# A change to a kernel

A Trainium2 kernel in Tile. Each change is traced through the code before it is run; then its result is given, and at the end why.

## The inputs

The reference program's inputs, by name, type and shape:

~~~text
x: float32 [8192, 32]
src: int32 [262144]
dst: int32 [262144]
edge_attr_32: float32 [262144, 32]
edge_attr_4: float32 [262144, 4]
edge_type_64: int32 [262144]
edge_weight: float32 [262144]
L0_gnn_weight: float32 [64, 32, 32]
L3_gnn_W1: float32 [32, 64]
L3_gnn_b1: float32 [64]
L3_gnn_W2: float32 [64, 256]
L3_gnn_b2: float32 [256]
L3_gnn_si_w0: float32 [8, 8]
L3_gnn_si_w1: float32 [8, 8]
~~~

## The kernel

This version passes the check below. Parts that the changes do not touch are left out, as marked.

~~~python
from contextlib import ExitStack
import numpy as np
import concourse.bacc as bacc
import concourse.bass as bass
import concourse.tile as tile
from concourse import mybir
from concourse._compat import with_exitstack
from concourse.bass_utils import run_bass_kernel_spmd
from concourse.masks import make_identity
FP = mybir.dt.float32
BF = mybir.dt.bfloat16
I32 = mybir.dt.int32
AF = mybir.ActivationFunctionType
OP = mybir.AluOpType
AX = mybir.AxisListType
PSUM = bass.MemoryType.PSUM
DRAM = bass.MemoryType.DRAM
P = 128
N = 8192
E = 262144
D = 32
R = 64
NB = N // P
EPS = 1e-5
ALPHA = 0.25
C110 = 1.0 / np.sqrt(3.0)
SI = 1.0 / np.sqrt(8.0)
TT = E // P
GT = 8
GG = TT // GT
WS = N // GG
WT = 32
LC = 8
NC = E // P
TG = 4
GE = TG * P
NPAD = NB * GE
NSLOT = E + NPAD
NG = NSLOT // GE
SG = 8
NSG = NG // SG
ST = SG * TG
NT = NSLOT // P
W = 40
BC = 16
CH = 64
CC = 512
NCC = P * D // CC
def ready(c):
    return min(GG, 4 * (LC * (c + 1) - 1) + 5)
def made_by(g):
    return min(CB, max(0, (g - 8 + 1) * CB // SP1))
RATE = lambda g: 1.5
# ... lines 54 to 86 left out
class Flow:
    def __init__(self, tc, engine, name):
        self.e, self.n, self.seen = engine, 0, {}
        self.sem = tc.alloc_semaphore(f"{name}_done")
    def after(self, *marks):
        for sem, n in filter(None, marks):
            if self.seen.get(id(sem), 0) < n:
                self.e.wait_ge(sem, n)
                self.seen[id(sem)] = n
        return self.e
    def mark(self, ins):
        ins.then_inc(self.sem, 1)
        self.n += 1
        self.seen_self = self.n
        return (self.sem, self.n)
class Landing:
    def __init__(self, tc, name):
        self.sem, self.n = tc.alloc_semaphore(name), 0
    def add(self, ins):
        ins.then_inc(self.sem, 16)
        self.n += 16
        return (self.sem, self.n)
    def mark(self):
        return (self.sem, self.n)
MS = 64
RG = 4
NU = N // 8
CB = 256
WB = 4
AW = 41200
NQ1 = 8
NC1 = 32
SP1 = GG - 8 - 4
U8 = mybir.dt.uint8
@with_exitstack
def in_order(ctx: ExitStack, tc, x, a, w0, w1, b1, w2, si, keep):
    nc = tc.nc
    dram = ctx.enter_context(tc.tile_pool(name="fdram", bufs=1, space=DRAM))
    const = ctx.enter_context(tc.tile_pool(name="fconst", bufs=1))
    pool = ctx.enter_context(tc.tile_pool(name="fps", bufs=1, space=PSUM))
    m = {}
    m["ytab"] = dram.tile([N * R, D], FP, name="fytab")
    m["xtab"] = dram.tile([N, D], FP, name="fxtab")
    m["hist"] = dram.tile([GG + 4, 8, 16], FP, name="fhist")
    for k in range(2):
        m[f"amat{k}"] = dram.tile([NC1 // 2, NQ1, P * 2048 + 2304], FP, name=f"famat{k}")
    m["cmat"] = dram.tile([CB, P, 2048], U8, name="fcmat")
    def sb(name, shape, dt=FP):
        m[name] = const.tile(shape, dt, name="f_" + name)
# ... lines 136 to 140 left out
    sb("iota_s", [P, P])
    sb("iota_b", [P, 16], BF)
    sb("pair", [P, P, 2], BF)
    sb("stack", [P, D])
    sb("upper", [P, P])
    sb("small", [P, 8])
    sb("lnf", [P, 3, LC * D])
    sb("lns", [P, 4, LC])
    sb("arena", [P, AW])
    m["bank"] = pool.tile([P, 8, 512], FP, name="bank")
    res = keep.tile([P, NB, D], FP, name="x_a")
    m["x_a"] = res
    bad = keep.tile([1, 1], I32, name="bad")
    with tc.tile_critical():
        raw_layers(tc, x, a, w0, w1, b1, w2, si, m, bad)
    return res, bad
def raw_layers(tc, x, a, w0, w1, b1, w2, si, m, bad):
    nc = tc.nc
    PE, V, A, G, S = (Flow(tc, e, n) for e, n in ((nc.tensor, "pe"), (nc.vector, "dve"), (nc.scalar, "act"),
                                                  (nc.gpsimd, "pool"), (nc.sync, "sp")))
    bank, arena = m["bank"], m["arena"]
    x_a, x_b, src, row, rel = (m[k] for k in ("x_a", "x_b", "src", "row", "rel"))
    ident, shift, stack, small = (m[k] for k in ("ident", "shift", "stack", "small"))
# ... lines 164 to 166 left out
    class Carve:
        def __init__(self, at=0):
            self.at = at
        def __call__(self, *shape, dt=FP, parts=P):
            n = int(np.prod(shape))
            words = n // {BF: 2, U8: 4}.get(dt, 1)
            v = arena[:parts, self.at:self.at + words]
            if dt != FP:
                v = v.bitcast(dt)
            self.at += words
            assert self.at <= AW, self.at
            if len(shape) == 2:
                v = v.rearrange("p (a b) -> p a b", b=shape[1])
            elif len(shape) == 3:
                v = v.rearrange("p (a b c) -> p a b c", b=shape[1], c=shape[2])
            elif len(shape) == 4:
                v = v.rearrange("p (a b c d) -> p a b c d", b=shape[1], c=shape[2], d=shape[3])
            return v
    def load(q, sem, dest, source):
        return Landing(tc, sem).add(q.e.dma_start(dest, source))
    def now(f):
        return (f.sem, f.n)
    def own(f, ins):
        mk = f.mark(ins)
        f.after(mk)
        return mk
    cut = Carve()
    meta_l = cut(P, 32, dt=BF)
    meta_k = cut(P, 32, dt=BF)
    meta_w = cut(P, 32)
    oh_l = cut(2, 8, P, 2, dt=BF)
    oh_k = cut(2, 8, 4 * 64, 2, dt=BF).rearrange("p b k (w s) r -> p b k w s r", s=64)
    w_p = cut(3, WB * 16, dt=BF)
    w_r = cut(2, WB * 16)
    st_c = cut(2, 4, 2, 256, dt=U8)
    sums1 = cut(2, 256)
    assert cut.at <= 16384
    slot1 = [arena[:, 16384 + 2048 * k:16384 + 2048 * (k + 1)] for k in range(8)]
    cut = Carve(16384)
    st_a = cut(2, 8, 4 * 64).rearrange("p b z (q h w) -> p b z q h w", q=4, h=2)
    cut = Carve(20992)
    rel_b = cut(TT, dt=BF)
    xr = cut(2, GT * D)
    cut = Carve(16384 + 6 * 2048)
    xg = cut(4, WT, D)
    oh = cut(4, GT // 2, P, 2, dt=BF)
    xp = cut(4, GT, 3, D, dt=BF)
    win = cut(64, D)
    y1 = cut(NB, D)
# ... lines 216 to 222 left out
    cut = Carve()
    oh_lo = cut(16 * GT, 16, 16, dt=BF)
    oh_hi = [cut(8 * GT, 16, 8, dt=BF)]
    dg = cut
    dg4, pre, idx, idx2 = dg(4, 64), dg(2, 64), dg(64, dt=I32), dg(64, dt=I32)
    NY = 5
    ys = cut(NY, 4, 512)
    w0_s = cut(R * D)
    xT = cut(NB // 4, P)
    oh_hi.append(cut(8 * GT, 16, 8, dt=BF))
    mask = cut(16, 16)
    c16 = cut(16, 16)
# ... lines 235 to 237 left out
    digits = x_b.rearrange("p d f -> p (d f)")
    hi_b = digits[:, 0:TT // 2].bitcast(BF)
    lo_b = digits[:, TT // 2:TT].bitcast(BF)
    iota = bank[:, 7, 0:P]
    iota2 = bank[:, 7, 0:P].bitcast(BF).rearrange("p (c r) -> p c r", r=2)
    w_ps = bank[:, 7, P:P + 3 * WB * 8]
    wv_ = w_ps.bitcast(BF).rearrange("p (c n) -> p c n", c=3)
    x_ps = bank[:, 7, 2 * P:2 * P + GT * D]
    dsti = rel.bitcast(I32)
# ... lines 247 to 268 left out
    own(G, G.e.affine_select(out=mask, in_=mask, compare_op=OP.is_ge, fill=0.0, base=0,
                             pattern=[[0, 16], [-8, 16]], channel_multiplier=1))
# ... lines 271 to 288 left out
    def beginnings():
# ... lines 290 to 345 left out
        f = 0
        while k < 64:
            V.e.tensor_copy(pre[:, 1 - f, 0:k], pre[:, f, 0:k])
            own(V, V.e.tensor_add(pre[:, 1 - f, k:], pre[:, f, k:], pre[:, f, 0:64 - k]))
# ... lines 350 to 352 left out
        PE.after(vm, g3, cm)
        pm = PE.mark(PE.e.matmul(bank[:, 6, 0:1], upper, pre[:, f, 63:64], start=True, stop=True))
        V.after(pm)
        own(V, V.e.tensor_copy(small[:, 7:8], bank[:, 6, 0:1]))
        own(V, V.e.tensor_scalar(idx, pre[:, 1 - f, :], small[:, 7:8], None, op0=OP.add))
# ... lines 358 to 363 left out
        for k in range(64):
            if k % 4 == 0 and k:
                for _ in range(2 if k < 48 else 1):
                    yield
                G.after(now(PE))
# ... lines 369 to 372 left out
        V.e.tensor_reduce(ok[:, 0:1], rel, AX.X, OP.max)
        own(V, V.e.tensor_reduce(ok[:, 1:2], rel, AX.X, OP.min))
        own(V, V.e.tensor_scalar(ok[:, 0:1], ok[:, 0:1], float(P - 1), None, op0=OP.is_gt))
        own(V, V.e.tensor_scalar(ok[:, 1:2], ok[:, 1:2], 0.0, ok[:, 0:1], op0=OP.is_lt, op1=OP.max))
# ... lines 377 to 381 left out
        PE.after(om)
        pm = PE.mark(PE.e.matmul(bank[0:1, 6, 8:9], ok[:, 3:4], small[:, 1:2], start=True, stop=True))
        V.after(pm)
        own(V, V.e.tensor_copy(bad, bank[0:1, 6, 8:9]))
    def indirect(dest, table, ix):
        return G.e.indirect_dma_start(out=dest, out_offset=None, in_=table,
                                      in_offset=bass.IndirectOffsetOnAxis(ap=ix, axis=0))
    PE.after(x_in, w_in, g1, g3)
# ... lines 390 to 394 left out
    for j in range(NB // 4):
        for c in range(4):
# ... lines 397 to 400 left out
            for h in range(2):
# ... lines 402 to 404 left out
                for q in (2 * h, 2 * h + 1):
                    ins = PE.e.matmul(bank[:, 2 * b + q % 2, :], xT[q * D:(q + 1) * D, j, :],
                                      w0_s[q * D:(q + 1) * D, c * 512:(c + 1) * 512], start=True, stop=True)
                pm = PE.mark(ins)
                Q = A if busy or h == 0 else V
                Q.after(pm, ld.mark() if ld.n else None)
                o, yp = ys[:, u, 2 * h:2 * h + 2, :], bank[:, 2 * b:2 * b + 2, :]
                freed[b] = Q.mark(Q.e.tensor_copy(o, yp) if Q is V else Q.e.activation(o, yp, AF.Copy))
            S.after(freed[(n - 2) % 3], freed[b])
            ld.add(S.e.dma_start(ytab[j * 4 * P * R:(j + 1) * 4 * P * R, :].rearrange(
# ... lines 415 to 418 left out
    TP = 8
    g_ld = [[Landing(tc, f"gath{k}_{n}") for n in range(WT // TP)] for k in range(4)]
    LAG = 2
# ... lines 422 to 424 left out
    def gathers(table, ix, s, t0=0, n=WT):
# ... lines 426 to 428 left out
        for t in range(t0, t0 + n):
            ld = g_ld[k][t // TP]
            if t % TP == 0:
                G.after(taken[k][t // TP])
                if len(under_way) >= LAG:
                    G.after(under_way[-LAG])
            indirect(xg[:, k, t, :], table[:, :], ix[:, s * WT + t:s * WT + t + 1]).then_inc(ld.sem, 16)
            ld.n += 16
            if t % TP == TP - 1:
                under_way.append(ld.mark())
        return k, under_way[-(WT // TP):]
    lnf, lns = m["lnf"], m["lns"]
    x_st = Landing(tc, "st_x")
    ln_last = [None]
    def normalize(l, c, acc, pm, x_in, x_out, x3=None, more=None):
        ds = slice(c * LC, (c + 1) * LC)
        y, yc, sq = (lnf[:, k].rearrange("p (d f) -> p d f", f=D) for k in range(3))
        V.after(pm, ln_last[0])
        read = own(V, V.e.tensor_add(y, acc.rearrange("p (d f) -> p d f", f=D), x_in[:, ds, :]))
        if more is not None:
            own(V, V.e.tensor_add(y, y, more[:, ds, :]))
        own(V, V.e.tensor_reduce(lns[:, 0], y, AX.X, OP.add))
        own(V, V.e.tensor_scalar(lns[:, 1], lns[:, 0], 1.0 / D, None, op0=OP.mult))
        vm = V.mark(V.e.tensor_sub(yc, y, lns[:, 1, :, None].to_broadcast([P, LC, D])))
        A.after(vm)
        V.after(A.mark(A.e.activation(sq, yc, AF.Square)))
# ... lines 455 to 457 left out
        xo = x_out[:, ds, :]
        ln_last[0] = V.mark(V.e.tensor_tensor(xo, yc, lns[:, 3, :, None].to_broadcast([P, LC, D]), op=OP.mult))
        if x3 is not None:
            r1, r2 = y, sq
            V.after(ln_last[0])
            own(V, V.e.tensor_copy(x3[:, ds, 0:D], xo))
            own(V, V.e.tensor_sub(r1, xo, x3[:, ds, 0:D]))
            own(V, V.e.tensor_copy(x3[:, ds, D:2 * D], r1))
            own(V, V.e.tensor_sub(r2, r1, x3[:, ds, D:2 * D]))
            ln_last[0] = V.mark(V.e.tensor_copy(x3[:, ds, 2 * D:], r2))
        if l == 2:
            S.after(ln_last[0])
            x_st.add(S.e.dma_start(xtab.rearrange("(d p) f -> p d f", p=P)[:, ds, :], xo))
        return read
    def windows(c, acc, free):
        d0 = c * LC
        todo = []
        for j in [0, 1, 2, 3, -2, -1, 4]:
            lo, hi = 0, LC
            while 4 * (d0 + lo) + j < 0:
                lo += 1
            while 4 * (d0 + hi - 1) + j >= GG:
                hi -= 1
            if lo < hi:
                todo.append((j, lo, hi))
        nw = win.shape[1] // 4
        wv = win.rearrange("p (d j) f -> p d j f", j=4)
        PE.after(*free)
        pieces = []
        for j, lo, hi in todo:
            g0 = (4 * (d0 + lo) + j) // 4 % nw
            cutat = lo + min(hi - lo, nw - g0)
            pieces.append((j, lo, cutat, g0))
            if cutat < hi:
                pieces.append((j, cutat, hi, 0))
        for n, (j, lo, hi, g0) in enumerate(pieces):
            ins = PE.e.matmul(acc[:, lo * D:hi * D].rearrange("p (d f) -> p d f", f=D),
                              shift[:, P - WS * j:2 * P - WS * j], wv[:, g0:g0 + hi - lo, j % 4, :],
                              start=(n == 0), stop=(n == len(pieces) - 1))
        return PE.mark(ins)
    def pairs(o, c, v):
        n = v.shape[-1] // 2
        return V.e.tensor_tensor(o, iota2[:, None, 0:c].to_broadcast([P, n, c, 2]),
                                 v.rearrange("p (n r) -> p n r", r=2)[:, :, None, :].to_broadcast([P, n, c, 2]),
                                 op=OP.is_equal)
    def one_hot(o, t, n):
        return V.e.tensor_tensor(o, iota[:, None, :].to_broadcast([P, n, P]),
                                 rel[:, t:t + n, None].to_broadcast([P, n, P]), op=OP.is_equal)
    def slots():
# ... lines 507 to 519 left out
        PE.after(vm)
        free = [None] * 4
        n = 0
        for f, dest in ((0, meta_l), (1, meta_k), (2, meta_w)):
            for k4 in range(8):
                b = n % 4
                n += 1
                PE.after(free[b])
                for k in range(4):
                    kp = 4 * k4 + k
                    ins = PE.e.transpose(bank[:, 3 + b, k * P:(k + 1) * P],
                                         rg[:, 2 * kp:2 * kp + 2, :, f].rearrange("p h s -> p (h s)"), ident)
                pm = PE.mark(ins)
                A.after(pm)
                free[b] = A.mark(A.e.activation(dest[:, :, 4 * k4:4 * k4 + 4].rearrange("p n k -> p k n"),
                                                bank[:, 3 + b, :].rearrange("p (k n) -> p k n", n=P), AF.Copy))
        return now(A)
    oh_used = [None, None]
    pair_free = [None, None]
# ... lines 539 to 541 left out
    def matrices(i):
# ... lines 543 to 565 left out
        for q in range(4):
# ... lines 567 to 570 left out
            for j in range(4):
                for h in range(2):
# ... lines 573 to 578 left out
                    ins = PE.e.matmul(o[:, 1], lo_, hi_[:, 3], start=False, stop=True)
            pm = PE.mark(ins)
            A.after(pm, st_ld[b].mark() if q == 0 and st_ld[b].n else None)
            A.e.activation(st_c[:, b, q], two[:, :, 0:256], AF.Copy)
            pair_free[u] = am = A.mark(A.e.activation(
                st_a[:, b, :, q].rearrange("p z h w -> p h z w"),
                two[:, :, 256:512].rearrange("p h (z w) -> p h z w", w=32), AF.Copy))
        oh_used[b] = pm
        S.after(am)
        st_ld[b].add(S.e.dma_start(amat[i // 128][i // 8 % 16, :, 0:P * 2048].rearrange("z (p w) -> p z w", w=2048)[:, :, 256 * (i % 8):256 * (i % 8 + 1)],
                                   st_a[:, b].rearrange("p z q h w -> p z (q h w)")))
        stored[i] = st_ld[b].add(S.e.dma_start(cmat[i], st_c[:, b].rearrange("p u h c -> p (u h c)")))
    order1 = plan()
    first_of = {}
    for n, (_, c, z, f, l) in enumerate(order1):
        first_of.setdefault(c, n)
    n_in = len(order1)
    got = [max([z + 1 for _, c, z, _, _ in order1 if c == k], default=0) for k in range(NC1)]
    late = [(c, z) for c in range(NC1) for z in range(got[c], NQ1)]
    items = [(c, z) for _, c, z, _, _ in order1] + late
    m_ld = [Landing(tc, f"ld_m{k}") for k in range(8)]
    land1, used1, loaded = {}, {}, [0]
    acc_free = [None]
    sums1_free = [None, None]
    turns = [0]
    turned = []
    added = []
    normed = {}
    def slot_of(n):
        r = n - n_in
        if r < 3:
            return 3 + n % 3, n - 3
        order = [3 + (n_in + k) % 3 for k in range(3)] + [0, 1, 2, 6, 7]
        return order[r % 8], (n - 8 if r >= 8 else None)
    def load1(n, *more):
        c, z = items[n]
        k, before = slot_of(n)
        S.after(stored[8 * c + 6], stored[8 * c + 7], used1.get(before), *more)
        land1[n] = m_ld[k].add(S.e.dma_start(slot1[k], amat[c // 16][c % 16, z, 0:P * 2048].rearrange("(p w) -> p w", w=2048)))
    def pump():
        while loaded[0] < len(items) and loaded[0] < n_in + 3:
            n = loaded[0]
            c, z = items[n]
            if made < 8 * (c + 1) or (n >= 3 and n - 3 not in used1):
                break
            load1(n)
            loaded[0] += 1
    def products(n, acc, first, last):
        c, z = items[n]
        k = slot_of(n)[0]
        PE.after(land1[n], normed[z])
        mv = slot1[k].rearrange("p (u h s j) -> p s u h j", h=2, s=8, j=4)
        for s in range(8):
            q = s % 4
            ins = PE.e.matmul(acc[q * D:(q + 1) * D, :].rearrange("p (u h j) -> p u h j", h=2, j=4),
                              x_b[:, 8 * z + s, :], mv[:, s], start=(first and s < 4), stop=(last and s >= 4),
                              tile_position=(0, q * D))
        used1[n] = pm = PE.mark(ins)
        return pm
    def take(dest, acc, pm, *free):
        A.after(pm, *free)
        return A.mark(A.e.activation(dest.rearrange("p (u j h) -> p u h j", h=2, j=4),
                                     acc.rearrange("p (u h j) -> p u h j", h=2, j=4), AF.Copy))
    def turn_back():
        while turned:
            c, k, am = turned.pop(0)
            PE.after(am)
            for d in range(2):
                ins = PE.e.matmul(bank[:, 6, 256 + d * D:256 + (d + 1) * D], sums1[:, k, d * P:(d + 1) * P], stack,
                                  start=True, stop=True)
            sums1_free[k] = tm = PE.mark(ins)
            added.append((c, tm))
    def add_up():
        while added:
            c, tm = added.pop(0)
            V.after(tm)
            o, v = y1[:, 2 * c:2 * c + 2, :], bank[:, 6, 256:256 + 2 * D].rearrange("p (d f) -> p d f", f=D)
            acc_free[0] = own(V, V.e.tensor_copy(o, v) if c not in begun1 else V.e.tensor_add(o, v, o))
            begun1.add(c)
    begun1 = set()
    def layer1(g):
        while order1 and order1[0][0] == g:
            _, c, z, first, last = order1.pop(0)
            n = n_in - len(order1) - 1
            PE.after(acc_free[0])
            pm = products(n, bank[:, 6, 0:256], first, last)
            pump()
            if last:
                k = turns[0] % 2
                turns[0] += 1
                turned.append((c, k, take(sums1[:, k], bank[:, 6, 0:256], pm, sums1_free[k])))
        pump()
    NS = TT // WT
    NO = 4
# ... lines 673 to 678 left out
    FIRST = 8
# ... lines 680 to 682 left out
    AHEAD = 12
# ... lines 684 to 687 left out
    def fetch_rows(g, h, let):
        if g < GG:
            G.after(let)
            gathers(ytab, row, g * GT // WT, g * GT % WT + h * GT // 2, GT // 2)
            if h == 1:
                landed[g] = under_way[-1]
    def parts(g):
# ... lines 695 to 706 left out
        prev_parts[0] = V.mark(V.e.tensor_tensor(part[2], tf(r), tf(x_ps), op=OP.subtract))
        return prev_parts[0]
    def bank_out(n):
        V.after(sums_of[per * n + per - 1])
        agg_free[n % 2] = vm = V.mark(V.e.tensor_reduce(
            win[:, per * n % 64:per * n % 64 + per, :], bank[:, n % 2, 0:per * 3 * D].rearrange("p (g c f) -> p g f c", c=3, f=D),
            AX.X, OP.add))
        return vm
    prev_parts = [None]
    for g in range(AHEAD):
        for h in range(2):
            fetch_rows(g, h, None)
    for g in range(GG + 2):
        if g >= 2 and (g - 2) % per == per - 1:
            vm = bank_out((g - 2) // per)
            while done < NB // LC and ready(done) <= g - 1:
                acc = bank[:, (g - 2) // per % 2, 0:LC * D]
                agg_free[(g - 2) // per % 2] = vm = normalize(0, done, acc, windows(done, acc, (vm,)), x_a, x_b)
                normed[done] = ln_last[0]
                done += 1
        if g >= GG:
# ... lines 728 to 734 left out
        if c == 0:
            PE.after(agg_free[bk])
        for t in range(GT):
            ins = PE.e.matmul(bank[:, bk, 3 * c * D:3 * (c + 1) * D], oh[:, h, t // 2, :, t % 2],
                              xp[:, g % 4, t].rearrange("p c f -> p (c f)"), start=(t == 0), stop=(t == GT - 1))
        oh_free[h] = sums_of[g] = PE.mark(ins)
        turn_back()
        fetch_rows(g + AHEAD, 0, sums_of[g])
        if g >= FIRST:
            upto = min(CB, (g - FIRST + 1) * CB // SP1)
            while made < upto:
                matrices(made)
                made += 1
        add_up()
        fetch_rows(g + AHEAD, 1, now(PE))
        layer1(g)
    cut = Carve(32768)
    x3 = cut(NB, 3 * D, dt=BF)
    sums = cut(2, 512)
    TOP = cut.at
    si_s, sis = cut(P), cut(P)
    zx = cut(2, P)
    assert cut.at <= end0 - NB * D
    z = row.bitcast(FP).rearrange("p (d f) -> p d f", f=D)
    end = (now(PE), now(V), now(A), stored[CB - 2], stored[CB - 1])
    V.after(now(PE), now(A))
    A.after(now(PE), now(V))
    turn_back()
    add_up()
    for c in range(NC1):
        if c not in begun1:
            V.e.memset(y1[:, 2 * c:2 * c + 2, :], 0.0)
    cast = {}
    c_ld = [Landing(tc, f"ld_cm{k}") for k in range(2)]
    land = {}
    u8 = [arena[:, 8192 * k:8192 * (k + 1)].bitcast(U8) for k in range(2)]
    ring = [arena[:, 16384 + 4096 * k:16384 + 4096 * (k + 1)].bitcast(BF) for k in range(4)]
    def bring(c):
        if c < 16:
            S.after(*(cast[c - 2][-1] if c >= 2 else end))
            land[32 + c] = c_ld[c % 2].add(S.e.dma_start(u8[c % 2].rearrange("p (i w) -> p i w", w=2048),
                                                         cmat[16 * c:16 * (c + 1)].rearrange("i p w -> p i w")))
    while loaded[0] < min(len(items), n_in + 8):
        load1(loaded[0], *end)
        loaded[0] += 1
    PE.after(ln_last[0], acc_free[0])
    sum_bank = [None, None]
    sum_free = [None, None]
    out_free = [None, None]
    pend = None
    outs = [0]
    zm = V.mark(V.e.memset(si_s, 0.0))
    S.after(zm)
    si_ld = Landing(tc, "ld_si")
    for q in range(4):
        si_in = si_ld.add(S.e.dma_start(si_s[q * D:(q + 1) * D, q * D:(q + 1) * D], si))
    zf = [None, None]
    own_part = [None]
    zx_in = {}
    def self_part(j):
        xv = x_b[:, 4 * j:4 * j + 4, :].rearrange("p d f -> p (d f)")
        u = j % 2
        if j == 0:
            V.after(si_in)
            own_part[0] = V.mark(V.e.tensor_scalar(sis, si_s, float(SI), None, op0=OP.mult))
        PE.after(ln_last[0], zf[u], own_part[0])
        tm = PE.mark(PE.e.transpose(bank[:, 4 + u, 0:P], xv, ident))
        A.after(tm)
        zx_in[j] = A.mark(A.e.activation(zx[:, u], bank[:, 4 + u, 0:P], AF.Copy))
    def self_rest(j):
        xv = x_b[:, 4 * j:4 * j + 4, :].rearrange("p d f -> p (d f)")
        u = j % 2
        PE.after(zx_in[j], zf[1 - u])
        V.after(PE.mark(PE.e.matmul(bank[:, 6, 0:P], zx[:, u], sis, start=True, stop=True)))
        zf[u] = V.mark(V.e.tensor_add(z[:, 4 * j:4 * j + 4, :].rearrange("p d f -> p (d f)"), bank[:, 6, 0:P], xv))
    def turn(l, c, n, am):
        nb = 2 if l == 1 else 4
        kk = 128 if l == 1 else 96
        o = outs[0] % 2
        d0 = c * nb % LC
        PE.after(am, out_free[o] if d0 == 0 else None)
        for d in range(nb):
            ins = PE.e.matmul(bank[:, 2 + o, (d0 + d) * D:(d0 + d + 1) * D], sums[0:kk, n % 2, d * P:(d + 1) * P],
                              stack[0:kk, :], start=True, stop=True)
        sum_free[n % 2] = pm = PE.mark(ins)
        if d0 + nb == LC:
            out_free[o] = normalize(l, c * nb // LC, bank[:, 2 + o, 0:LC * D], pm, x_b if l == 1 else x_a,
                                    x_a if l == 1 else x_b, x3 if l == 1 else None,
                                    y1 if l == 1 else None)
            outs[0] += 1
    ring_free = [None] * 4
    SHARE = (0, 48, 104, 128)
    def widen(c):
        if c >= 16:
            return
        cast[c] = []
        v = u8[c % 2].rearrange("p (u r) -> p u r", r=256)
        for k in range(4):
            o = ring[k].rearrange("p (u r) -> p u r", r=64)
            ms = []
            for e, F in enumerate((V, A, G)):
                us = slice(SHARE[e], SHARE[e + 1])
                F.after(land[32 + c], ring_free[k])
                src_, dst_ = v[:, us, 64 * k:64 * (k + 1)], o[:, us, :]
                ms.append(F.mark(F.e.activation(dst_, src_, AF.Copy) if F is A else F.e.tensor_copy(dst_, src_)))
            cast[c].append(ms)
    n = n_in
    for c in range(NC1):
        b = c % 2
        PE.after(sum_bank[b])
        for e in range(got[c], NQ1):
            pm = products(n, bank[:, b, 0:256], e == got[c], e == NQ1 - 1)
            if n + 8 < len(items):
                load1(n + 8)
            n += 1
        sum_bank[b] = am = take(sums[:, b, 0:256], bank[:, b, 0:256], pm, sum_free[b])
        if pend:
            turn(*pend)
        pend = (1, c, c, am)
    bring(0)
    bring(1)
    turn(*pend)
    for k in range(4):
        ring_free[k] = pm
    widen(0)
    PE.after(ln_last[0])
    lag = []
    self_todo, self_open = [], []
    for c in range(16):
        n = 32 + c
        b = n % 2
        if len(lag) > 1:
            c0 = lag[0][1]
            turn(*lag.pop(0))
            if c0 % 2 == 1:
                self_todo += [c0 - 1, c0]
        for j in self_open:
            self_rest(j)
        self_open = [j for j in self_todo if j < c - 3][:2]
        for j in self_open:
            self_todo.remove(j)
            self_part(j)
        PE.after(sum_bank[b])
        for k in range(4):
            PE.after(*cast[c][k])
            mv = ring[k].rearrange("p (u s j) -> p s u j", s=16, j=4)
            for s in range(16):
                ins = PE.e.matmul(bank[0:96, b, 0:512].rearrange("p (u j) -> p u j", j=4), x3[:, 16 * k + s, :], mv[:, s],
                                  start=(k == 0 and s == 0), stop=(k == 3 and s == 15))
            ring_free[k] = pm = PE.mark(ins)
        bring(c + 2)
        widen(c + 1)
        A.after(pm, sum_free[b])
        sum_bank[b] = am = A.mark(A.e.activation(
            sums[0:96, b, 0:512].rearrange("p (u j h) -> p u h j", h=2, j=4),
            bank[0:96, b, 0:512].rearrange("p (u h j) -> p u h j", h=2, j=4), AF.Copy))
        lag.append((2, c, n, am))
    for x in lag:
        turn(*x)
        if x[1] % 2 == 1:
            self_todo += [x[1] - 1, x[1]]
    free = [now(PE), now(V), now(A), now(G)]
    for j in self_open:
        self_rest(j)
# ... lines 899 to 904 left out
    taken[:] = [[None] * (WT // TP) for _ in range(4)]
    G.after(*free)
    w1_s = cut(64)
    b1_s = cut(1)
# ... lines 909 to 916 left out
    MW = 344
    NP, NO = 6, 6
# ... lines 919 to 924 left out
    assert cut.at <= TOP
    S.after(*free)
    V.after(*free)
    own(V, V.e.tensor_copy(iota, iota_s))
    c_ld = Landing(tc, "ld_c")
# ... lines 930 to 939 left out
    NQ = TT // 4
    G.after(x_st.mark())
    batch = {}
    def fetch(s):
        k = s % 3
        S.after(ef_free[k], sh_free[k])
        e_in = e_ld[k].add(S.e.dma_start(ef[:, k], a["ea32"][:, 2 * s:2 * s + 2, :]))
        s_in = s_ld[k].add(S.e.dma_start(sh[:, k].rearrange("p t c -> p (t c)"),
                                         a["ea4"][:, 4 * s * WT:4 * (s + 1) * WT]))
        batch[s] = dict(e=e_in, s=s_in)
    AHEAD = 8
    rows = {}
    factor = {}
    def fetch_rows(q):
        if q < NQ:
            G.after(quad.get(q - AHEAD, {}).get("w"))
            rows[q // 2] = gathers(xtab, src, q // 8, q % 8 * 4, 4)
# ... lines 957 to 980 left out
    fetch(2)
    PE.after(*free)
    A.after(*free)
    A.after(c_in, hm)
    h_free = None
    w_free = [zf[0], zf[1]]
    agg_free = [None, None]
    quad = {}
# ... lines 989 to 991 left out
    def w_bank():
        k = nxt[0] % 2
        nxt[0] += 1
        return k, bank[:, 3 + 2 * k:5 + 2 * k, :].rearrange("p b (h c) -> p (b h) c", c=256)
    def hidden(q):
        s = q // 8
        k = s % 3
        PE.after(batch[s]["e"], quad.get(q - 1, {}).get("h", h_free))
        for h in range(2):
            r = q % 4 + h
            ins = PE.e.matmul(bank[64 * h:64 * h + 64, 2, :], w1_s[r * D:(r + 1) * D, :],
                              ef[r * D:(r + 1) * D, k, (q % 8) // 4, :], start=True, stop=True,
                              tile_position=(r * D, 64 * h))
        pm = PE.mark(ins)
        if q % 8 == 6:
            ef_free[k] = pm
        for h in range(2):
            A.after(pm, quad.get(q + h - 4, {}).get("w"))
            quad[q + h] = dict(h=A.mark(A.e.activation(hs[0:64, (q + h) % 4], bank[64 * h:64 * h + 64, 2, :], AF.Relu,
                                                       bias=b1_s[64 * h:64 * h + 64])))
    for q in range(AHEAD):
        fetch_rows(q)
    factors(0)
    PE.after(c_in, *zf)
    hidden(0)
    for q in range(NQ + LAG3 + 2):
# ... lines 1018 to 1028 left out
        if 0 <= c < NQ:
            g = c // 2
            PE.after(quad[c + 2]["v"], agg_free[g % 2] if c % 2 == 0 else None)
            for t in range(4):
                ins = PE.e.matmul(bank[:, g % 2, 0:MW], oh[:, c % NO, t, :], p[:, c % NP, t, :],
# ... lines 1034 to 1069 left out
        if ins is not None:
            d = V.mark(ins)
            if q < NQ + 2:
                quad.setdefault(q, {})["v"] = d
            if q < NQ:
                w_free[k] = d
# ... lines 1076 to 1083 left out
        if 0 <= c < NQ and c % 2 == 1:
# ... lines 1085 to 1092 left out
            agg_free[g % 2] = gm
            while done < NB // LC and ready(done) <= g + 1:
                k, wp = w_bank()
                acc = bank[:, 3 + 2 * k, 0:LC * D]
                w_free[k] = normalize(3, done, acc, windows(done, acc, (w_free[k], gm)), z, x_a)
                done += 1
@with_exitstack
def any_order(ctx: ExitStack, tc, x, src, dst, ea32, ea4, et, ew, w0, w1, b1, w2, si, out):
    nc = tc.nc
    V, A, G, T = nc.vector, nc.scalar, nc.gpsimd, nc.tensor
    dram = ctx.enter_context(tc.tile_pool(name="dram", bufs=1, space=DRAM))
    const = ctx.enter_context(tc.tile_pool(name="const", bufs=1))
    recs = dram.tile([NSLOT, W], FP, name="recs")
    ytab = dram.tile([N * R, D], FP, name="ytab")
    xtabs = [dram.tile([N, D], FP, name=f"xtab{i}") for i in range(3)]
    parts = [dram.tile([NG, P, D], FP, name=f"parts{i}") for i in range(4)]
    ident = const.tile([P, P], FP, name="ident")
    make_identity(nc, ident)
    iota_n = const.tile([P, P], FP, name="iota_n")
    G.iota(iota_n, pattern=[[1, P]], base=0, channel_multiplier=0, allow_small_or_imprecise_dtypes=True)
    iota_p = const.tile([P, 1], FP, name="iota_p")
    G.iota(iota_p, pattern=[[0, 1]], base=0, channel_multiplier=1, allow_small_or_imprecise_dtypes=True)
    eps = const.tile([P, 1], FP, name="eps")
    V.memset(eps, EPS)
    ones_f = const.tile([P, P], FP, name="ones_f")
    V.memset(ones_f, 1.0)
    gsel = const.tile([P, 5, NB], FP, name="gsel")
    with ExitStack() as ph:
        big = ph.enter_context(tc.tile_pool(name="big", bufs=1))
        wk = ph.enter_context(tc.tile_pool(name="wk", bufs=2))
        rp = ph.enter_context(tc.tile_pool(name="rp", bufs=3))
        ps = ph.enter_context(tc.tile_pool(name="ps", bufs=1, space=PSUM))
        dst_i = big.tile([P, NC], I32, name="dst_i")
        nc.sync.dma_start(dst_i, dst.rearrange("(p c) -> p c", p=P))
        src_i = big.tile([P, NC], I32, name="src_i")
        A.dma_start(src_i, src.rearrange("(p c) -> p c", p=P))
        et_i = big.tile([P, NC], I32, name="et_i")
        A.dma_start(et_i, et.rearrange("(p c) -> p c", p=P))
        ew_s = big.tile([P, NC], FP, name="ew_s")
        nc.sync.dma_start(ew_s, ew.rearrange("(p c) -> p c", p=P))
        bk_i = big.tile([P, NC], I32, name="bk_i")
        V.tensor_scalar(bk_i, dst_i, 7, None, op0=OP.arith_shift_right)
        bk = big.tile([P, NC], BF, name="bk")
        V.tensor_copy(bk, bk_i)
        lo_i = big.tile([P, NC], I32, name="lo_i")
        V.tensor_scalar(lo_i, dst_i, 127, None, op0=OP.bitwise_and)
        cnt = big.tile([P, NB], FP, name="cnt")
        for b in range(NB):
            eq = wk.tile([P, NC], BF, name="eq")
            V.tensor_scalar(eq, bk, float(b), None, op0=OP.is_equal, op1=OP.add, accum_out=cnt[:, b:b + 1])
        upper = big.tile([P, P], FP, name="upper")
        V.tensor_scalar(upper, iota_n, iota_p, None, op0=OP.is_gt)
        upper_b = big.tile([P, P], BF, name="upper_b")
        V.tensor_copy(upper_b, upper)
        ones_b = big.tile([P, P], BF, name="ones_b")
        V.memset(ones_b, 1.0)
        def groups_of(shape, n, name):
            i = big.tile(shape, I32, name=name + "_i")
            V.tensor_scalar(i, n, float(GE - 1), None, op0=OP.add)
            j = big.tile(shape, I32, name=name + "_j")
            V.tensor_scalar(j, i, GE.bit_length() - 1, None, op0=OP.arith_shift_right)
            f = big.tile(shape, FP, name=name)
            V.tensor_copy(f, j)
            return f
        nb_ps = ps.tile([NB, P], FP, name="pa")
        T.matmul(nb_ps, cnt, ones_f, start=True, stop=True)
        pg = groups_of([NB, P], nb_ps, "pg")
        gs_ps = ps.tile([P, NB], FP, name="pa")
        T.matmul(gs_ps, pg, upper[:NB, :NB], start=True, stop=True)
        gstart = big.tile([P, NB], FP, name="gstart")
        V.tensor_copy(gstart, gs_ps)
        ge_ps = ps.tile([P, NB], FP, name="pa")
        T.matmul(ge_ps, pg, ident[:NB, :NB], start=True, stop=True)
        gend = big.tile([P, NB], FP, name="gend")
        V.tensor_add(gend, gstart, ge_ps)
        gid = big.tile([P, 5], FP, name="gid")
        G.iota(gid, pattern=[[P, 5]], base=0, channel_multiplier=1, allow_small_or_imprecise_dtypes=True)
        for c in range(5):
            lt = big.tile([P, NB], FP, name="lt")
            V.tensor_scalar(lt, gend, gid[:, c:c + 1], None, op0=OP.is_gt)
            V.scalar_tensor_tensor(gsel[:, c, :], gstart, gid[:, c:c + 1], lt, op0=OP.is_le, op1=OP.mult)
        nn_ps = ps.tile([P, 1], FP, name="pa")
        cnt2 = big.tile([P, NB, 2], FP, name="cnt2")
        V.tensor_copy(cnt2, cnt[:, :, None].to_broadcast([P, NB, 2]))
        T.matmul(nn_ps, cnt2.rearrange("p b h -> p (b h)"), ones_f[:, :1], start=True, stop=True)
        pn = big.tile([P, 2], FP, name="pn")
# ... lines 1179 to 1181 left out
        half = big.tile([P, NB, 2], FP, name="half")
        G.iota(half, pattern=[[2, NB], [0, 2]], base=0, channel_multiplier=0, allow_small_or_imprecise_dtypes=True)
        par_i = big.tile([P, 1], I32, name="par_i")
        G.iota(par_i, pattern=[[0, 1]], base=0, channel_multiplier=1)
        par_j = big.tile([P, 1], I32, name="par_j")
        V.tensor_scalar(par_j, par_i, 1, None, op0=OP.bitwise_and)
        par = big.tile([P, 1], FP, name="par")
        V.tensor_copy(par, par_j)
        even = big.tile([P, 1], FP, name="even")
        V.tensor_scalar(even, par, -1.0, 1.0, op0=OP.mult, op1=OP.add)
        m2 = big.tile([P, P], FP, name="m2")
        V.tensor_scalar(m2, half.rearrange("p b h -> p (b h)"), iota_p, even, op0=OP.is_gt, op1=OP.mult)
        pre_ps = ps.tile([P, 2], FP, name="pa")
        T.matmul(pre_ps, m2, pn, start=True, stop=True)
        pre = big.tile([P, 2], FP, name="pre")
        V.tensor_copy(pre, pre_ps)
        tot_ps = ps.tile([P, 1], FP, name="pa")
        T.matmul(tot_ps, even.to_broadcast([P, P]), pn[:, 0:1], start=True, stop=True)
        sc = big.tile([P, 8], FP, name="sc")
# ... lines 1201 to 1203 left out
        bix = big.tile([P, 1], FP, name="bix")
# ... lines 1205 to 1211 left out
        jv = big.tile([P, half_ge], FP, name="jv")
        G.iota(jv, pattern=[[1, half_ge]], base=0, channel_multiplier=0, allow_small_or_imprecise_dtypes=True)
        V.tensor_scalar(s_(7), par, float(half_ge), None, op0=OP.mult)
        jw = big.tile([P, half_ge], FP, name="jw")
        V.tensor_scalar(jw, jv, s_(7), None, op0=OP.add)
        used = big.tile([P, half_ge], FP, name="used")
        V.tensor_scalar(used, jw, s_(1), s_(6), op0=OP.is_lt, op1=OP.mult)
        ppos = big.tile([P, half_ge], I32, name="ppos")
        V.scalar_tensor_tensor(ppos, jw, s_(5), used, op0=OP.add, op1=OP.add)
        prec = big.tile([P, W], FP, name="prec")
        V.memset(prec, 0.0)
        V.memset(prec[:, 2:3], float(P))
        def scatter(pos, rec):
            st = G.indirect_dma_start(
                out=recs[:, :], out_offset=bass.IndirectOffsetOnAxis(ap=pos, axis=0), in_=rec, in_offset=None)
            tc.declare_no_dep(st.ins, group="recs", reason="each edge has a row of its own")
            tc.add_to_no_dep_group("recs", st.ins)
        iota_b = big.tile([P, NB, BC], BF, name="iota_b")
        G.iota(iota_b, pattern=[[1, NB], [0, BC]], base=0, channel_multiplier=0, allow_small_or_imprecise_dtypes=True)
        before = big.tile([P, BC, BC], BF, name="before")
        V.tensor_tensor(before, iota_n[:, :BC, None].to_broadcast([P, BC, BC]),
                        iota_n[:, None, :BC].to_broadcast([P, BC, BC]), op=OP.is_gt)
        w0_s = big.tile([D, R * D], FP, name="w0_s")
        nc.sync.dma_start(w0_s, w0)
        x_t = big.tile([P, NB, D], FP, name="x_t")
        A.dma_start(x_t, x.rearrange("(j p) d -> p j d", p=P))
        def table(j):
            tp = ps.tile([D, P], FP, name="pt")
            T.transpose(tp, x_t[:, j, :], ident)
            xT = wk.tile([D, P], FP, name="xT")
            A.activation(xT, tp, AF.Copy)
            yp = ps.tile([P, R * D], FP, name="py")
            for k in range(4):
                T.matmul(yp[:, k * 512:(k + 1) * 512], xT, w0_s[:, k * 512:(k + 1) * 512], start=True, stop=True)
            ys = wk.tile([P, R * D], FP, name="ys")
            A.activation(ys, yp, AF.Copy)
            nc.sync.dma_start(ytab[j * P * R:(j + 1) * P * R, :].rearrange("(p r) d -> p (r d)", p=P), ys)
        run = wk.tile([P, NB], FP, name="run")
# ... lines 1250 to 1252 left out
        for ch in range(NC // CH):
            cs = slice(ch * CH, (ch + 1) * CH)
            e32 = rp.tile([P, CH, D], FP, name="e32", bufs=2)
            nc.sync.dma_start(e32, ea32_v[:, cs, :])
            e4 = rp.tile([P, CH, 4], FP, name="e4", bufs=2)
            A.dma_start(e4, ea4_v[:, cs, :])
            rec = rp.tile([P, CH, W], FP, name="rec")
# ... lines 1260 to 1267 left out
            pw = wk.tile([P, nk, BC, BC], BF, name="pw")
# ... lines 1269 to 1273 left out
            pos = wk.tile([P, nk, BC], FP, name="pos")
            V.tensor_reduce(pos, pw, AX.X, OP.add)
            sel = wk.tile([P, nk, BC], FP, name="sel")
            for k in range(nk):
                oh = wk.tile([P, NB, BC], BF, name="oh")
                V.tensor_tensor(oh, iota_b, bkc[:, k, None, :].to_broadcast([P, NB, BC]), op=OP.is_equal)
                s = wk.tile([P, NB], BF, name="s")
                with nc.allow_low_precision(reason="whole numbers up to 16"):
                    V.tensor_reduce(s, oh, AX.X, OP.add)
                pp = ps.tile([P, 2, NB], FP, name="pp", bufs=2)
                T.matmul(pp[:, 0], upper_b, s, start=True, stop=True)
                T.matmul(pp[:, 1], ones_b, s, start=True, stop=True)
                base = wk.tile([P, NB], FP, name="base")
                V.tensor_add(base, run, pp[:, 0])
                nrun = wk.tile([P, NB], FP, name="run")
                V.tensor_add(nrun, run, pp[:, 1])
                run = nrun
                pr = wk.tile([P, NB, BC], FP, name="pr")
                V.tensor_tensor(pr, oh, base[:, :, None].to_broadcast([P, NB, BC]), op=OP.mult)
                V.tensor_reduce(sel[:, k], pr.rearrange("p b c -> p c b"), AX.X, OP.add)
            posi = wk.tile([P, CH], I32, name="posi", bufs=3)
# ... lines 1295 to 1301 left out
    keep = ctx.enter_context(tc.tile_pool(name="keep", bufs=1))
    meta = keep.tile([P, NT, 4], FP, name="meta")
    xa = keep.tile([NB, P * D], FP, name="xa")
    xb = keep.tile([NB, P * D], FP, name="xb")
    nc.sync.dma_start(xa, x.rearrange("(b n) d -> b (n d)", b=NB))
    recs_v = recs.rearrange("(g p t) w -> p g (t w)", p=P, t=TG)
    def gather(dest, table, idx):
        G.indirect_dma_start(out=dest, out_offset=None, in_=table,
                             in_offset=bass.IndirectOffsetOnAxis(ap=idx, axis=0))
    def layer(l, table, x_in, x_out):
        with ExitStack() as ph:
            sb = ph.enter_context(tc.tile_pool(name=f"sb{l}", bufs=2))
            pst = ph.enter_context(tc.tile_pool(name=f"ps{l}", bufs=1, space=PSUM))
            if l == 3:
                w1_s = sb.tile([P, TG, 64], FP, name="w1_s", bufs=1)
# ... lines 1317 to 1319 left out
                b1_s = sb.tile([64, 1], FP, name="b1_s", bufs=1)
                nc.sync.dma_start(b1_s, b1)
                w2_s = sb.tile([65, 256], FP, name="w2_s", bufs=1)
                nc.sync.dma_start(w2_s, w2)
                hts = []
                for k in range(3):
                    h = sb.tile([65, TG, P], FP, name=f"h{k}", bufs=1)
                    V.memset(h[64:65], 1.0)
                    hts.append(h)
            for g in range(NSG):
                ts = slice(g * ST, (g + 1) * ST)
                gs = slice(g * SG, (g + 1) * SG)
                if l in (0, 3):
                    rc = sb.tile([P, ST, W], FP, name="rc", bufs=3)
# ... lines 1334 to 1336 left out
                idx = sb.tile([P, ST], I32, name="idx", bufs=3)
                V.tensor_copy(idx, meta[:, ts, 1 if l == 0 else 0])
                xg = sb.tile([P, ST, D], FP, name="xg", bufs=3)
                for t in range(ST):
                    gather(xg[:, t, :], table[:, :], idx[:, t:t + 1])
                if l == 1:
                    msg = sb.tile([P, ST, D], FP, name="msg")
                    V.tensor_tensor(msg, xg, meta[:, ts, 3:4].to_broadcast([P, ST, D]), op=OP.mult)
                elif l == 3:
                    msg = edge_products(sb, pst, g, rc, xg, w1_s, b1_s, w2_s, hts)
                else:
                    msg = xg
                agg = pst.tile([P, SG, D], FP, name="agg", bufs=2)
                for q in range(SG):
                    oh = sb.tile([P, TG, P], FP, name="oh", bufs=4)
# ... lines 1352 to 1356 left out
                ag = sb.tile([P, SG, D], FP, name="ag")
                A.activation(ag, agg, AF.Copy)
                A.dma_start(parts[l][gs].rearrange("g n d -> n g d"), ag)
        with ExitStack() as ph:
            sb = ph.enter_context(tc.tile_pool(name=f"ln{l}", bufs=2))
            pst = ph.enter_context(tc.tile_pool(name=f"lnps{l}", bufs=2, space=PSUM))
            pv = parts[l].rearrange("g n d -> g (n d)")
            if l == 3:
                si_s = sb.tile([P, P], FP, name="si_s", bufs=1)
# ... lines 1366 to 1368 left out
                sis = sb.tile([P, P], FP, name="sis", bufs=1)
                V.tensor_scalar(sis, si_s, float(SI), None, op0=OP.mult)
            for c in range(NCC):
                cs = slice(c * CC, (c + 1) * CC)
                nn = CC // D
                pt = sb.tile([P, 5, CC], FP, name="pt")
                nc.sync.dma_start(pt[:, 0:4, :], pv[0:4 * P, cs].rearrange("(a p) f -> p a f", p=P))
                A.dma_start(pt[0:NG - 4 * P, 4, :], pv[4 * P:, cs])
                acc = pst.tile([NB, CC], FP, name="acc")
                for a in range(5):
                    k = P if a < 4 else NG - 4 * P
                    T.matmul(acc, gsel[:k, a, :], pt[:k, a, :], start=(a == 0), stop=(a == 4))
                y = sb.tile([NB, nn, D], FP, name="y")
                yf = y.rearrange("b n d -> b (n d)")
                V.tensor_add(yf, acc, x_in[:, cs])
                if l == 3:
                    xt_p = pst.tile([P, 4, NB], FP, name="xt_p")
                    for q in range(4):
                        T.transpose(xt_p[:, q, :], x_in[:, c * CC + q * P:c * CC + (q + 1) * P], ident[:NB, :NB])
                    xt = sb.tile([P, 4, NB], FP, name="xt")
                    A.activation(xt, xt_p, AF.Copy)
                    sip = pst.tile([NB, CC], FP, name="sip")
# ... lines 1391 to 1393 left out
                st = sb.tile([NB, 4, nn], FP, name="st")
                V.tensor_reduce(st[:, 0], y, AX.X, OP.add)
                V.tensor_scalar(st[:, 1], st[:, 0], 1.0 / D, None, op0=OP.mult)
                yc = sb.tile([NB, nn, D], FP, name="yc")
                V.tensor_sub(yc, y, st[:, 1, :, None].to_broadcast([NB, nn, D]))
                sq = sb.tile([NB, nn, D], FP, name="sq")
                A.activation(sq, yc, AF.Square)
                V.tensor_reduce(st[:, 2], sq, AX.X, OP.add)
                sd = sb.tile([NB, nn], FP, name="sd")
# ... lines 1403 to 1408 left out
    def edge_products(sb, pst, g, rc, xg, w1_s, b1_s, w2_s, hts):
        sh = sb.tile([P, ST, 4], FP, name="sh")
        V.tensor_scalar(sh, rc[:, :, 4:8], ALPHA, None, op0=OP.mult)
        shc = sb.tile([P, ST, 3], FP, name="shc")
        V.tensor_scalar(shc, rc[:, :, 5:8], float(ALPHA * C110), None, op0=OP.mult)
        v = xg[:, :, 8:].rearrange("p t (i m) -> p t i m", m=3)
        a0 = sb.tile([P, ST, 16], FP, name="a0")
        V.tensor_tensor(a0[:, :, 0:8], xg[:, :, 0:8], sh[:, :, 0:1].to_broadcast([P, ST, 8]), op=OP.mult)
        vs = sb.tile([P, ST, 8, 3], FP, name="vs")
        V.tensor_tensor(vs, v, shc[:, :, None, :].to_broadcast([P, ST, 8, 3]), op=OP.mult)
        V.tensor_reduce(a0[:, :, 8:16], vs, AX.X, OP.add)
        vm = sb.tile([P, ST, 3, 8], FP, name="vm")
        V.tensor_tensor(vm.rearrange("p t m i -> p t (m i)").rearrange("p t (m i) -> p t i m", i=8), v,
                        sh[:, :, None, 0:1].to_broadcast([P, ST, 8, 3]), op=OP.mult)
        msg = sb.tile([P, ST, D], FP, name="msg")
        red = sb.tile([P, ST, 4, 8], FP, name="red")
        ea = sb.tile([P, ST * D], FP, name="ea")
        A.activation(ea.rearrange("p (t f) -> p t f", f=D), rc[:, :, 8:], AF.Copy)
        for q in range(SG):
            qs = slice(q * TG, (q + 1) * TG)
            ef_p = pst.tile([P, P], FP, name="ef_p")
            T.transpose(ef_p, ea[:, q * P:(q + 1) * P], ident)
            ef = sb.tile([P, P], FP, name="ef")
            A.activation(ef, ef_p, AF.Copy)
            h_p = pst.tile([64, TG, P], FP, name="h_p")
# ... lines 1434 to 1437 left out
            w_p = pst.tile([P, TG, 256], FP, name="w_p", bufs=2)
            for t in range(TG):
                T.matmul(w_p[:, t, :], h[:, t, :], w2_s, start=True, stop=True)
            p0 = sb.tile([P, TG, 8, 16], FP, name="p0")
# ... lines 1442 to 1444 left out
            p1 = sb.tile([P, TG, 4, 64], FP, name="p1")
# ... lines 1446 to 1453 left out
        tm = sb.tile([P, ST, 8, 3], FP, name="tm")
# ... lines 1455 to 1464 left out
def gnn_kernel(ctx: ExitStack, tc, x, src, dst, ea32, ea4, et, ew, w0, w1, b1, w2, si, laid, out):
    nc = tc.nc
    keep = ctx.enter_context(tc.tile_pool(name="result", bufs=1))
    res, bad = in_order(tc, x, laid, w0, w1, b1, w2, si, keep)
    n_bad = nc.values_load(bad[0:1, 0:1], min_val=0, max_val=P)
    with tc.If(n_bad == 0) as fits:
        nc.sync.dma_start(out.rearrange("(d p) f -> p d f", p=P), res)
    with fits.Else():
        any_order(tc, x, src, dst, ea32, ea4, et, ew, w0, w1, b1, w2, si, out)
def kernel(**inputs):
# ... lines 1475 to 1494 left out
    rec = np.concatenate([rec, np.tile(np.array([0, N, 0], np.int32), (MS, 1))]).view(np.float32).reshape(-1, RG * 3)
# ... lines 1496 to 1501 left out
    args = [nc.dram_tensor(k, v.shape, mybir.dt.from_np(v.dtype), kind="ExternalInput").ap()
            for k, v in arrays.items()]
    more = {k[5:]: nc.dram_tensor(k, v.shape, mybir.dt.from_np(v.dtype), kind="ExternalInput").ap()
            for k, v in laid.items()}
    out = nc.dram_tensor("out_x", (N, D), FP, kind="ExternalOutput").ap()
# ... lines 1507 to 1511 left out
~~~

## The check

Each version is built for the chip and then run in the instruction-level simulator with its race detector on. The run must end, and the outputs must be finite and agree with the reference within bounds. A version can fail by a data race, a semaphore race, a deadlock, NaN or inf, wrong values, a read of memory that it has not written, or a refusal by the build. The simulator fills memory that was never written with NaN and refuses most reads of bytes that still belong to an earlier tile. Tile gives a tile its slot at its first write; tiles of one tag take their slots in the order in which the code first writes them, while other ready work may be reordered; a deadlock over slots is found when the kernel is built.

## Change 1, to the kernel above

~~~diff
--- before.py
+++ after.py
@@ -608,8 +608,8 @@
         r = n - n_in
         if r < 3:
             return 3 + n % 3, n - 3
-        order = [3 + (n_in + k) % 3 for k in range(3)] + [0, 1, 2, 6, 7]
-        return order[r % 8], (n - 8 if r >= 8 else None)
+        order = [3 + (n_in + k) % 3 for k in range(3)] + [0, 1, 2]
+        return order[r % 6], (n - 6 if r >= 6 else None)
     def load1(n, *more):
         c, z = items[n]
         k, before = slot_of(n)
@@ -767,16 +767,18 @@
     cast = {}
     c_ld = [Landing(tc, f"ld_cm{k}") for k in range(2)]
     land = {}
-    u8 = [arena[:, 8192 * k:8192 * (k + 1)].bitcast(U8) for k in range(2)]
-    ring = [arena[:, 16384 + 4096 * k:16384 + 4096 * (k + 1)].bitcast(BF) for k in range(4)]
-    def bring(c):
+    u8 = [arena[:, k:k + 8192].bitcast(U8) for k in (0, 16384)]
+    ring = [arena[:, k:k + 4096].bitcast(BF) for k in (8192, 12288, 28672, 24576)]
+    def bring(c, *free):
         if c < 16:
-            S.after(*(cast[c - 2][-1] if c >= 2 else end))
+            S.after(*(cast[c - 2][-1] if c >= 2 else free))
             land[32 + c] = c_ld[c % 2].add(S.e.dma_start(u8[c % 2].rearrange("p (i w) -> p i w", w=2048),
                                                          cmat[16 * c:16 * (c + 1)].rearrange("i p w -> p i w")))
-    while loaded[0] < min(len(items), n_in + 8):
+    while loaded[0] < min(len(items), n_in + 6):
         load1(loaded[0], *end)
         loaded[0] += 1
+    bring(0, *end)
+    G.after(*end)
     PE.after(ln_last[0], acc_free[0])
     sum_bank = [None, None]
     sum_free = [None, None]
@@ -797,7 +799,7 @@
         if j == 0:
             V.after(si_in)
             own_part[0] = V.mark(V.e.tensor_scalar(sis, si_s, float(SI), None, op0=OP.mult))
-        PE.after(ln_last[0], zf[u], own_part[0])
+        PE.after(normed2[j // 2], zf[u], own_part[0])
         tm = PE.mark(PE.e.transpose(bank[:, 4 + u, 0:P], xv, ident))
         A.after(tm)
         zx_in[j] = A.mark(A.e.activation(zx[:, u], bank[:, 4 + u, 0:P], AF.Copy))
@@ -822,14 +824,17 @@
                                     x_a if l == 1 else x_b, x3 if l == 1 else None,
                                     y1 if l == 1 else None)
             outs[0] += 1
+            if l == 2:
+                normed2[c * nb // LC] = ln_last[0]
+    normed2 = {}
     ring_free = [None] * 4
     SHARE = (0, 48, 104, 128)
-    def widen(c):
+    def widen(c, ks=range(4)):
         if c >= 16:
             return
-        cast[c] = []
+        cast.setdefault(c, [])
         v = u8[c % 2].rearrange("p (u r) -> p u r", r=256)
-        for k in range(4):
+        for k in ks:
             o = ring[k].rearrange("p (u r) -> p u r", r=64)
             ms = []
             for e, F in enumerate((V, A, G)):
@@ -844,19 +849,19 @@
         PE.after(sum_bank[b])
         for e in range(got[c], NQ1):
             pm = products(n, bank[:, b, 0:256], e == got[c], e == NQ1 - 1)
-            if n + 8 < len(items):
-                load1(n + 8)
+            if n + 6 < len(items):
+                load1(n + 6)
             n += 1
         sum_bank[b] = am = take(sums[:, b, 0:256], bank[:, b, 0:256], pm, sum_free[b])
         if pend:
             turn(*pend)
         pend = (1, c, c, am)
-    bring(0)
-    bring(1)
+        if c == NC1 // 2:
+            widen(0, range(3))
+    bring(1, pm)
     turn(*pend)
-    for k in range(4):
-        ring_free[k] = pm
-    widen(0)
+    ring_free[3] = pm
+    widen(0, [3])
     PE.after(ln_last[0])
     lag = []
     self_todo, self_open = [], []
~~~

### Trace

1. The diff, in order.
 - `slot_of`: the rotation after the first three shrinks from eight slots to six (`slot1[0..5]`, arena words 16384 to 28672), with `before` = n - 6.
 - `u8` moves to words 0:8192 and 16384:24576. `ring` moves to 8192, 12288, 28672 and 24576, each 4096 words.
 - `bring` takes its waits as arguments. `bring(0, *end)` is issued early, and `G.after(*end)` is added.
 - The preload goes to `n_in + 6`.
 - `self_part` waits on `normed2[j // 2]`, which `turn` fills for l == 2.
 - `widen` takes `ks`. `widen(0, range(3))` runs at c == 16, and `widen(0, [3])` after the loop with `ring_free[3] = pm`.
 - `load1(n + 6)` replaces `load1(n + 8)`, and `bring(1, pm)` waits on the last product.

2. Slots. With r = n - n_in, r = 0, 1, 2 go to 3 + n % 3. `order` begins with `3 + (n_in + k) % 3`, so r = 6 gets the slot of r = 0, and `before` = n - 6 is exactly that item. r = 3, 4, 5 use slots 0, 1, 2, whose former bytes are `st_a` (16384 to 20480), `rel_b` and `xr`. The `end` marks hold `stored[CB - 2]`, `stored[CB - 1]` and PE, V, A. In the loop `load1(n + 6)` follows `products(n)`, which sets `used1[n]`. The last trips stop at `len(items)`. No slot is refilled before its reader is done.

3. New places against live slots.
 - `u8[1]` covers slots 0 to 3 and `ring[3]` covers slots 4 and 5. `bring(1, pm)` and `ring_free[3] = pm` both use the mark of the last product, and the Trainium skill's TensorE page states that matmuls complete in program order. Both are covered.
 - `ring[2]` is 28672:32768, formerly `xg` (4 x 32 x 32 = 4096 words). Layer 1 no longer uses slots 6 and 7, and the `xg` readers precede `end`.
 - `u8[0]` covers `meta_l`, `meta_k` and `meta_w`, 2048 + 2048 + 4096 = 8192 words. The printed work on them precedes `end`; the body of `matrices` is partly left out.

4. `ring[0]` and `ring[1]` cover 8192:16384. The first carve, by addition: `oh_l` 8192 to 10240, `oh_k` to 14336, `w_p` to 14432, `w_r` to 14560, `st_c` to 15584, `sums1` to 16096. `st_c` is read by DMA into `cmat`; the last two stores are in `end`, and each `st_ld` counts cumulatively, so it is covered. `sums1` lies inside `ring[1]`. Question: is every use of `sums1` ordered before `widen(0, range(3))`?

5. Uses of `sums1`. `take(sums1[:, k], ...)` on ScalarE writes it inside `layer1`, before `now(A)` in `end`. `turn_back` reads it on TensorE: `PE.e.matmul(bank[:, 6, ...], sums1[:, k, d * P:(d + 1) * P], stack, ...)`. The order of lines after the main loop is: `end = (now(PE), ...)` first, then `V.after`, `A.after`, then `turn_back()` and `add_up()`. So any matmuls issued by this final `turn_back` carry a PE mark higher than the one in `end`.

6. The three writers of `ring[1]` at c == 16, with `SHARE = (0, 48, 104, 128)` and 64 bf16 (32 words) per u:
 - V writes 12288 to 13824, clear of `sums1`.
 - A writes 13824 to 15616, touching `sums1` at 15584 to 15616.
 - G writes 12288 + 3328 = 15616 to 16384, over `sums1` words 15616 to 16096.

 A is covered: `take` for c = 0 waits on a product mark later on PE than `turn_back`, and matmuls complete in order.

7. G: its waits are `G.after(*end)`, then `F.after(land[32 + c], ring_free[k])`. `ring_free[1]` is still None at c == 16. `land[32]` is the landing of `bring(0, *end)`, issued on S after the preloads. Could S carry the missing order? The preloads wait on `stored`, `end` and `used1.get(before)`. For r < 3 `before` is n - 3, a product issued in the main loop; for r = 3 to 5 it is None. The loads that wait on loop products, `load1(n + 6)`, come behind `bring(0)` on S. So S has seen nothing past `end`. No other printed G instruction between `end` and c == 16 waits on PE. The old code set `ring_free[k] = pm` for all four k before any widening, which ordered G after the last product; that wait is gone for k = 0, 1, 2.

8. Does the final `turn_back` have work? In each trip it runs before `layer1(g)`, so an accumulation closed by `layer1(255)` stays in `turned` (GG = 2048 / 8 = 256). For g = 256 and 257 the branch `if g >= GG:` starts lines left out, so a call there cannot be excluded. `plan`, which fixes when items close, is left out too. The indications are these: the calls `turn_back()` and `add_up()` stand after the loop, and `ready(6)` = 32 x 6 + 33 = 225, so the z = 6 products become possible only in the last thirty trips, for all 32 chunks. Work closing at g = 255 is likely, not proved. If it does, G's copy and the PE read of `sums1` are unordered. In time the matmuls would normally finish long before, so values would probably be right, but nothing orders them.

9. `widen` order: `cast[0]` is built by append to k = 0, 1, 2, 3, so `cast[0][-1]` is the k = 3 marks, and `bring(2)` waits on all three engines' last reads of `u8[0]`. `bring(3)` waits on `cast[1][-1]` likewise. The landings `c_ld[0]` and `c_ld[1]` are separate; each transfer into a buffer is waited for before the next is issued. No semaphore ambiguity appears.

10. Hang: V, A and G wait for `land[32]` at c == 16, and `bring(0)` needs only `end`, standing ahead of `si` and the later loads on S. No cycle forms.

11. `normed2`: `self_part(j)` reads `x_b[:, 4j:4j+4]`, inside chunk j // 2 of eight. `self_todo` takes c0 - 1 and c0 only after `turn` of odd c0, where `d0 + nb == LC` has called `normalize` and set `normed2[c0 // 2]`. For j = 0 and 1 the key is 0; for 14 and 15 it is 7. The mark is taken after the `x_out` write. Sound.

12. Weighing. The slot rotation, `u8[1]`, `ring[2]`, `ring[3]` and `normed2` close. The one open place is GpSimd's early copy into `ring[1]`, over the last words of `sums1`, with waits only up to `end`, which was taken before the final `turn_back`. It depends on unseen lines leaving an item in `turned`, which the drain after the loop makes probable. The forecast is a data race, with a pass if the drain is empty.

Verdict before the run: it fails with a data race (chance of passing: 40 in 100).

### Result

The version failed with a data race.

~~~text
RaceCondition: Single-core race (core 0)
WRITE(f_arena_86) without proper synchronization with prior op READ(f_arena_86) which is PE instruction #28954, but this WRITE is only synchronized with PE instructions through #28953.
Prior Instruction I-49700 :  PE Matmult wait:S[act_done]>=1294 out=[dt.float32@bank_87_set+3328:[[4096, 128], [1, 32]]] in=[dt.float32@f_stack_81_set:[[32, 128], [1, 32]], dt.float32@f_arena_86_set+15840:[[41200, 128], [1, 128]]] start_tensor_calc=True stop_tensor_calc=True tile_size=(128, 128) tile_position=(0, 0) 
Current Instruction I-50292 :  PL TensorCopy out=[dt.bfloat16@f_arena_86_set+31232:[[82400, 128], [1, 1536]]] in=[dt.uint8@f_arena_86_set+26688:[[164800, 128], [256, 24], [1, 64]]]  update:S[pool_done]++1
~~~

## Trying a fix

Steps 7 and 8 found this fault. Matmult #28954 reads `sums1[:, 1]` at word 15840 in the final `turn_back`. The Pool copy writes bf16 31232, word 15616, through word 16383, with PE waited for only through #28953. GpSimd needs the mark taken after that `turn_back`.

~~~diff
--- before.py
+++ after.py
@@ -779,5 +779,5 @@
         loaded[0] += 1
     bring(0, *end)
-    G.after(*end)
+    G.after(*end, now(PE))
     PE.after(ln_last[0], acc_free[0])
     sum_bank = [None, None]
~~~

At this line `now(PE)` is the mark on the last matmul of the final `turn_back`, and matmuls complete in order, so the Pool copy follows every read of `sums1`. ScalarE already waits for a later product, and VectorE stays below `sums1`. PE needs nothing from GpSimd to reach the mark, so no cycle arises. What remains is a second race in a left-out use of the moved ranges. Chance of passing: 86 in 100.

The patched version passed the check.

The pass confirms that a GpSimd wait for the drain's PE mark is enough for the check; the patched version was not run on a chip. It cures the fault and keeps the whole change. It gives up the freedom of GpSimd's `ring[0]` and `ring[2]` copies to start before the drain's matmuls end, though only `ring[1]` meets `sums1`. The same mark in `ring_free[1]` would be narrower for GpSimd.

## Why change 1 failed

A saved mark does not cover what its engine issues after the mark was taken, and `end` takes `now(PE)` before the final `turn_back()`. A wait for `end` therefore leaves the drain's reads open, as the message reports.

In the first kernel these bytes lay under `u8[1]`. There `bring(1)` followed the `load1(n + 8)` calls on the sync queue, whose waits on `used1` cover later PE products.

The Trainium skill's architecture page calls unsynchronized access to one memory a real hazard. Nothing orders the pair on a chip either. The copy also waits for a load of 4 MiB, but that load waits for no matmul of the drain; the failing version was not run on a chip.

The trace in hindsight. The forecast was right. Steps 5 to 7 decided it.

Step 8 rested on the left-out `plan` and on lines under `if g >= GG:`; the result settles that `turned` was not empty when the final drain began. Its remark that values would probably be right was a guess, not run.

Step 3 on `u8[0]` and step 4 on `st_c` lean on partly unseen `matrices`; the patched version keeps those placements and was accepted.

To carry over. When scratch memory is moved so that a writer is covered only by a saved set of marks, check that every earlier read or write of those bytes, late drains included, was issued before the marks were taken, or give the writer a later mark, and recheck for each engine which other waits the old placement relied on.
